# A change to a kernel

A Trainium2 kernel in Tile for eight cores. Each change is traced through the code before it is run; then its result is given, and at the end why.

## The inputs

From the reference program:

~~~python
kernel_name = 'mk_xattn_ffn_d1_seqx_r8_dc7007'
~~~

The reference program's inputs, by name, type and shape, before any split over the cores:

~~~text
x: bfloat16 [32, 64, 256]
ctx_2048: bfloat16 [32, 64, 256]
L0_xattn_Wq: bfloat16 [64, 64]
L0_xattn_bq: bfloat16 [64]
L0_xattn_Wk: bfloat16 [64, 64]
L0_xattn_bk: bfloat16 [64]
L0_xattn_Wv: bfloat16 [64, 64]
L0_xattn_bv: bfloat16 [64]
L0_xattn_Wo: bfloat16 [64, 64]
L0_xattn_bo: bfloat16 [64]
L0_ffn_w1: bfloat16 [704, 256]
L0_ffn_w2: bfloat16 [256, 704]
L0_ffn_w3: bfloat16 [704, 256]
~~~

## The kernel

This version passes the check below.

~~~python
import math
import ml_dtypes
import numpy as np
import concourse.bass as bass
import concourse.tile as tile
from concourse import mybir
F32 = mybir.dt.float32
BF16 = mybir.dt.bfloat16
F16 = mybir.dt.float16
ALU = mybir.AluOpType
ACTF = mybir.ActivationFunctionType
AX = mybir.AxisListType
NH, KC, T, C = 8, 8, 256, 64
HID = 704
HS = HID // 8
EPS = 1e-5
def input_shard_spec():
    ax = ("core_a", "core_b", "hbm")
    return {
        "x": (ax, None, None),
        "ctx_2048": (ax, None, None),
        "L0_ffn_w1": (ax, None),
        "L0_ffn_w3": (ax, None),
        "L0_ffn_w2": (None, ax),
    }
def _consts():
    inv = 1.0 / (10000.0 ** (np.arange(0, KC, 2, dtype=np.float32) / KC))
    ang = np.arange(T, dtype=np.float32)[None, :] * inv[:, None]
    cos, sin = np.cos(ang), np.sin(ang)
    r = np.arange(128) % 32
    f = r % 4
    qt = np.where((r < 16)[:, None], cos[f], sin[f])
    kt = np.where(((r // 8) % 2 == 0)[:, None], cos[f], sin[f])
    tabs = np.concatenate([qt, kt], axis=1).astype(np.float16)
    sel = np.zeros((2, 64, 256), np.float32)
    for h in range(NH):
        for rr in range(32):
            col = h * 32 + rr
            j = rr % 8
            for which in range(2):
                plain = (rr < 16) if which == 0 else ((rr // 8) % 2 == 0)
                if plain:
                    sel[which, h * 8 + j, col] = 1.0
                elif j < 4:
                    sel[which, h * 8 + j + 4, col] = -1.0
                else:
                    sel[which, h * 8 + j - 4, col] = 1.0
    pack = np.zeros((128, 1024), np.uint16)
    pack[0:64, 0:256] = sel[0].astype(ml_dtypes.bfloat16).view(np.uint16)
    pack[64:128, 0:256] = sel[1].astype(ml_dtypes.bfloat16).view(np.uint16)
    pack[:, 256:768] = tabs.view(np.uint16)
    pack[:, 768:896] = np.eye(128, dtype=np.float32).astype(ml_dtypes.bfloat16).view(np.uint16)
    pack[:, 896:1024] = np.eye(128, dtype=np.float16).view(np.uint16)
    return pack.view(ml_dtypes.bfloat16)
def kernel(tc, ins, outs):
    nc = tc.nc
    out = outs[0]
    pack_d = nc.inline_tensor(_consts(), "const_pack")
    ET = mybir.EngineType
    with (
        tc.sbuf_pool(name="cst", bufs=1) as cst,
        tc.sbuf_pool(name="wk", bufs=2) as wk,
        tc.sbuf_pool(name="pp", bufs=6) as ppool,
        tc.psum_pool(name="ps", bufs=1) as ps,
        tc.psum_pool(name="pj", bufs=2) as pjp,
        tc.psum_pool(name="pso", bufs=1) as pso,
        tc.psum_pool(name="pss", bufs=2) as pss,
    ):
        xs = cst.tile([128, 2, T], BF16, name="xs")
        cs = cst.tile([128, 2, T], BF16, name="cs")
        pack = cst.tile([128, 1024], BF16, name="pack")
        wqk = cst.tile([128, 64], BF16, name="wqk")
        wvo = cst.tile([64, 2, 64], BF16, name="wvo")
        bqk = cst.tile([128, 1], BF16, name="bqk")
        bvo = cst.tile([128, 2], BF16, name="bvo")
        w13 = cst.tile([HS, 2, 256], BF16, name="w13")
        w2s = cst.tile([128, 2, HS], BF16, name="w2s")
        wmine = cst.tile([128, 608], BF16, name="wmine")
        wall = cst.tile([128, 8, 608], BF16, name="wall")
        wsum = cst.tile([128, 4], F32, name="wsum")
        wsums = cst.tile([128, 8, 4], F32, name="wsums")
        every = [cst.tile([128, 8, T], BF16, name=f"every{p}") for p in range(2)]
        mine = [cst.tile([128, T], BF16, name=f"mine{p}") for p in range(2)]
        cc_ctx = tc.collective(
            replica_groups=[list(range(8))],
            shared_outs=[wsums[:], wall[:], every[0][:], every[1][:]],
            sems=4,
        )
        def col(n):
            return ins[f"L0_xattn_{n}"][:].rearrange("(a b) -> a b", b=1)
        sel = pack[:, 0:256]
        tabs = pack[:, 256:768].bitcast(F16).rearrange("q (a t) -> q a t", a=2)
        idb = pack[:, 768:896]
        idh = pack[:, 896:1024].bitcast(F16)
        mhalf = cst.tile([128, 1], F32, name="mhalf")
        phalf = cst.tile([128, 1], F32, name="phalf")
        ones = cst.tile([128, 128], F32, name="ones")
        scr = cst.tile([128, 1], F32, name="scr")
        wrm = cst.tile([128, 512], BF16, name="wrm")
        v9 = [cst.tile([128, 2, NH, 9], BF16, name=f"v9_{b}") for b in range(4)]
        woT = cst.tile([128, 128], F16, name="woT")
        poall = pso.tile([128, 2, 2, NH, 9], F32, name="poall")
        wqs = cst.tile([128, 256], F16, name="wqs")
        wks = cst.tile([128, 256], BF16, name="wks")
        wvT = cst.tile([128, 64], BF16, name="wvT")
        bias = cst.tile([128, 4], F32, name="bias")
        bo2 = cst.tile([128, 1], F32, name="bo2")
        wm = cst.tile([128, 3], F32, name="wm")
        wsc = cst.tile([128, 3], F32, name="wsc")
        xn = [cst.tile([128, T], F16, name=f"xn{p}") for p in range(2)]
        on = [cst.tile([128, 2, 128], F16, name=f"on{p}") for p in range(2)]
        S2 = (EPS / 127.0) ** 2
        def loads():
            nc.sync.dma_start(out=xs[:], in_=ins["x"].rearrange("(p a) c t -> (a c) p t", a=2))
            nc.scalar.dma_start(out=pack[:, 0:768], in_=pack_d[:, 0:768])
            nc.sync.dma_start(out=wqk[0:64, :], in_=ins["L0_xattn_Wq"][:, :])
            nc.sync.dma_start(out=cs[:], in_=ins["ctx_2048"].rearrange("(p a) c t -> (a c) p t", a=2))
            nc.sync.dma_start(out=bqk[0:64, :], in_=col("bq"))
            nc.sync.dma_start(out=w13[:, 0, :], in_=ins["L0_ffn_w1"][:, :])
            nc.sync.dma_start(out=w13[:, 1, :], in_=ins["L0_ffn_w3"][:, :])
            nc.sync.dma_start(out=w2s[:], in_=ins["L0_ffn_w2"].rearrange("(k q) h -> q k h", q=128))
            nc.sync.dma_start(out=pack[:, 768:1024], in_=pack_d[:, 768:1024])
            nc.sync.dma_start(out=wvo[:, 0, :], in_=ins["L0_xattn_Wv"][:, :])
            nc.sync.dma_start(out=wvo[:, 1, :], in_=ins["L0_xattn_Wo"][:, :])
            nc.gpsimd.dma_start(out=wqk[64:128, :], in_=ins["L0_xattn_Wk"][:, :])
            nc.gpsimd.dma_start(out=bqk[64:128, :], in_=col("bk"))
        def loads2():
            for i, n in enumerate(("bv", "bo")):
                for d in range(2):
                    nc.gpsimd.dma_start(out=bvo[d * 64 : d * 64 + 64, i : i + 1], in_=col(n))
        def fills():
            nc.vector.memset(wrm[:], 0.0)
            nc.vector.memset(mhalf[:], -0.5)
            nc.vector.memset(phalf[:], 0.5)
            nc.scalar.activation(out=scr[:], in_=mhalf[:], func=ACTF.Exp)
            nc.vector.memset(ones[:], 1.0)
            nc.vector.memset(wsum[:], 0.0)
            for b in range(4):
                nc.vector.memset(v9[b][:], 1.0)
            nc.vector.memset(wmine[:], 0.0)
            nc.vector.memset(woT[:], 0.0)
        def ln_stats(src, nm):
            st = wk.tile([128, 6], F32, name="st" + nm)
            mv = wk.tile([128, 2], F32, name="mv" + nm)
            nc.vector.bn_stats(out=st[:], in_=src)
            nc.vector.bn_aggr(out=mv[:], in_=st[:])
            return mv
        def ln1_a(p):
            mv = ln_stats(xs[:, p, :], "1")
            ve = wk.tile([128, 1], F32, name="ve1")
            rs = wk.tile([128, 1], F32, name="rs1")
            nc.vector.tensor_scalar(out=ve[:], in0=mv[:, 1:2], scalar1=EPS, scalar2=None, op0=ALU.add)
            nc.gpsimd.tensor_tensor(out=rs[:], in0=ve[:], in1=mhalf[:], op=ALU.pow)
            return mv, rs
        def ln1_b(p, mv, rs, eng):
            eng.tensor_scalar(out=xn[p][:], in0=xs[:, p, :], scalar1=mv[:, 0:1], scalar2=rs[:], op0=ALU.subtract, op1=ALU.mult)
        def warm(dst, n):
            for _ in range(n):
                nc.tensor.matmul(dst, lhsT=wrm[:, 0:128], rhs=wrm[:, 0 : dst.shape[-1]], start=True, stop=True)
        def prep_w(which):
            w = slice(which * 64, which * 64 + 64)
            pq = pjp.tile([128, 256], F32, name="pq", tag="j")
            for d in range(2):
                nc.tensor.matmul(pq[d * 64 : d * 64 + 64, :], lhsT=wqk[w, :], rhs=sel[w, :], start=True, stop=True)
            nc.scalar.activation(out=(wks if which else wqs)[:], in_=pq[:], func=ACTF.Copy)
        def prep_b():
            pb = [ps.tile([128, 2], F32, name="pb0", tag="m")[:], poall[:, 0, 0, 0, 0:2]]
            for which in range(2):
                w = slice(which * 64, which * 64 + 64)
                for j in range(2):
                    nc.tensor.matmul(pb[which][:, j : 1 + j], lhsT=sel[w, j * 128 : j * 128 + 128], rhs=bqk[w, :], start=True, stop=True)
                nc.vector.tensor_copy(out=bias[:, which * 2 : which * 2 + 2], in_=pb[which])
        def prep_vo():
            pvo = ps.tile([128, 512], F32, name="pvo", tag="m")
            for d in range(2):
                nc.tensor.matmul(pvo[d * 64 : d * 64 + 64, 0:64], lhsT=wvo[:, 0, :], rhs=idb[0:64, 0:64], start=True, stop=True)
                nc.tensor.matmul(pvo[d * 64 : d * 64 + 64, 64:128], lhsT=wvo[:, 1, :], rhs=idb[0:64, 0:64], start=True, stop=True)
            nc.vector.tensor_copy(out=wvT[:], in_=pvo[:, 0:64])
            for d in range(2):
                s = slice(d * 64, d * 64 + 64)
                nc.vector.tensor_copy(out=woT[s, s], in_=pvo[s, 64:128])
        def prep_bo():
            pbo = ps.tile([128, 512], F32, name="pbo", tag="m")
            nc.tensor.matmul(pbo[:, 0:1], lhsT=woT[:], rhs=bvo[:, 0:1], start=True, stop=True)
            nc.vector.tensor_tensor(out=bo2[:], in0=pbo[:, 0:1], in1=bvo[:, 1:2], op=ALU.add)
        strips = [[[cst.tile([128, 2, T], F16, name=f"st{p}{w}{j}") for j in range(2)] for w in range(2)] for p in range(2)]
        def rope_mm(b, which, j):
            p, a = b // 2, b % 2
            s = slice(a * 64, a * 64 + 64)
            pj = pjp.tile([128, T], F32, name="pj", tag="j")
            src = cs[s, p, :] if which else xn[p][s, :]
            nc.tensor.matmul(pj[:], lhsT=(wks if which else wqs)[s, j * 128 : j * 128 + 128], rhs=src, start=True, stop=True)
            def finish():
                nc.vector.scalar_tensor_tensor(
                    out=strips[p][which][j][:, a], in0=pj[:], scalar=bias[:, which * 2 + j : which * 2 + j + 1],
                    in1=tabs[:, which, :], op0=ALU.add, op1=ALU.mult,
                )
            return finish
        def rope(b, which, j):
            rope_mm(b, which, j)()
        def rope2(p, which, j):
            fs = [rope_mm(2 * p + a, which, j) for a in range(2)]
            for f in fs:
                f()
        def vproj(b):
            p, a = b // 2, b % 2
            s = slice(a * 64, a * 64 + 64)
            pv = ps.tile([128, 2, 64], F32, name="pv", tag="m")
            for st in range(2):
                nc.tensor.matmul(pv[:, st, :], lhsT=cs[s, p, st * 128 : st * 128 + 128], rhs=wvT[s, :], start=True, stop=True)
            nc.vector.tensor_copy(
                out=v9[b][:, :, :, 0:8].rearrange("q a h c -> q (a h) c"),
                in_=pv[:].rearrange("q a (h c) -> q (a h) c", c=8),
            )
        pS, pe = {}, {}
        def scores(e):
            b, hp = e // 4, e % 4
            pS[e] = pss.tile([128, 2, 2, T], F32, name="pS", tag="s")
            for st in range(2):
                for hh in range(2):
                    h = hp * 2 + hh
                    j, r = h // 4, slice((h % 4) * 32, (h % 4) * 32 + 32)
                    nc.tensor.matmul(
                        pS[e][:, hh, st, :], lhsT=strips[b // 2][1][j][r, b % 2, st * 128 : st * 128 + 128],
                        rhs=strips[b // 2][0][j][r, b % 2, :], start=True, stop=True, tile_position=((h % 4) * 32, 0),
                    )
        def expo(e):
            pe[e] = ppool.tile([128, 2, 2, T], BF16, name="pe")
            nc.scalar.activation(out=pe[e][:], in_=pS[e][:], func=ACTF.Exp, scale=1.0 / math.sqrt(KC))
        def pv_mm(e):
            b, hp = e // 4, e % 4
            for hh in range(2):
                h = hp * 2 + hh
                for tt in range(2):
                    for st in range(2):
                        nc.tensor.matmul(
                            poall[:, b % 2, tt, h, :], lhsT=pe[e][:, hh, st, tt * 128 : tt * 128 + 128],
                            rhs=v9[b][:, st, h, :], start=st == 0, stop=st == 1,
                        )
        def normalise(b):
            p, a = b // 2, b % 2
            po = poall[:, a]
            rd = wk.tile([128, 16], F32, name="rd")
            nc.vector.reciprocal(out=rd[:], in_=po.rearrange("q a h c -> q (a h) c")[:, :, 8])
            for tt in range(2):
                nc.vector.tensor_tensor(
                    out=on[p][:, tt, a * 64 : a * 64 + 64].rearrange("q (h c) -> q h c", c=8),
                    in0=po[:, tt, :, 0:8],
                    in1=rd[:, tt * 8 : tt * 8 + 8].unsqueeze(2).broadcast_to([128, 8, 8]), op=ALU.mult,
                )
        def absmax(dst, src):
            nc.vector.tensor_reduce(out=dst, in_=src, axis=AX.X, op=ALU.max, apply_absolute_value=True)
        class Ffn:
            def __init__(f, p, aux):
                f.p, f.aux = p, aux
                def t(n, w, dt=F32, np_=128):
                    return cst.tile([np_, w], dt, name=f"{n}_{p}")
                f.oT = t("oT", T, F16)
                f.x1, f.xc, f.xq = t("x1", T), t("xc", T), t("xq", T, F16)
                f.ve, f.se, f.rse, f.am, f.ac, f.ra, f.isx = (t(n, 1) for n in ("ve", "se", "rse", "am", "ac", "ra", "isx"))
                f.c0, f.c1, f.rc, f.ec, f.t0, f.t1, f.rh, f.c2 = (t(n, 1) for n in ("c0", "c1", "rc", "ec", "t0", "t1", "rh", "c2"))
                f.xqT = cst.tile([128, 2, 128], BF16, name=f"xqT_{p}")
                f.g, f.mg = t("g", HID), t("mg", 2)
                f.th = [t(f"th{ch}", 352) for ch in range(2)]
                f.hq = t("hq", HID, F16)
                f.hqT = cst.tile([HS, 8, 128], BF16, name=f"hqT_{p}")
                f.p13, f.pth = {}, {}
            def o_tr(f, pool, tag):
                f.pt = pool.tile([128, 2, 128], F16, name="ptO", tag=tag)
                for tt in range(2):
                    nc.tensor.transpose(f.pt[:, tt, :], on[f.p][:, tt, :], idh)
            def o_evac(f, act):
                src = f.pt[:].rearrange("q a b -> q (a b)")
                if act:
                    nc.scalar.activation(out=f.oT[:], in_=src, func=ACTF.Copy)
                else:
                    nc.vector.tensor_copy(out=f.oT[:], in_=src)
            def proj(f):
                f.px = pjp.tile([128, T], F32, name="px", tag="j")
                nc.tensor.matmul(f.px[:], lhsT=woT[:], rhs=f.oT[:], start=True, stop=True)
            def norm_a(f):
                nc.vector.scalar_tensor_tensor(out=f.x1[:], in0=f.px[:], scalar=bo2[:], in1=xs[:, f.p, :], op0=ALU.add, op1=ALU.add)
                mv = ln_stats(f.x1[:], "2")
                nc.vector.tensor_scalar(out=f.ve[:], in0=mv[:, 1:2], scalar1=EPS, scalar2=S2, op0=ALU.add, op1=ALU.mult)
                nc.gpsimd.tensor_tensor(out=f.se[:], in0=f.ve[:], in1=phalf[:], op=ALU.pow)
                f.aux.tensor_scalar(out=f.xc[:], in0=f.x1[:], scalar1=mv[:, 0:1], scalar2=None, op0=ALU.subtract)
            def norm_b(f):
                absmax(f.am[:], f.xc[:])
                nc.vector.tensor_scalar(out=f.ac[:], in0=f.am[:], scalar1=1.0 / 127.0, scalar2=f.se[:], op0=ALU.mult, op1=ALU.max)
                nc.vector.reciprocal(out=f.ra[:], in_=f.ac[:])
                f.aux.tensor_scalar(out=f.xq[:], in0=f.xc[:], scalar1=f.ra[:], scalar2=1536.0, op0=ALU.mult, op1=ALU.add)
                nc.vector.reciprocal(out=f.rse[:], in_=f.se[:])
                nc.gpsimd.tensor_scalar(out=f.isx[:], in0=f.ac[:], scalar1=f.rse[:], scalar2=EPS / 127.0, op0=ALU.mult, op1=ALU.mult)
                nc.gpsimd.tensor_tensor(out=f.c0[:], in0=f.isx[:], in1=wm[:, 0:1], op=ALU.mult)
                nc.gpsimd.tensor_tensor(out=f.c1[:], in0=f.isx[:], in1=wm[:, 1:2], op=ALU.mult)
            def x_tr(f):
                f.ptx = ps.tile([128, 2, 128], F16, name="ptx", tag="m")
                for dk in range(2):
                    nc.tensor.transpose(f.ptx[:, dk, :], f.xq[:, dk * 128 : dk * 128 + 128], idh)
            def x_evac(f):
                nc.vector.tensor_scalar(out=f.xqT[:], in0=f.ptx[:], scalar1=-1536.0, scalar2=None, op0=ALU.add)
            def bounds(f):
                nc.vector.reciprocal(out=f.rc[:], in_=f.c1[:])
                nc.gpsimd.tensor_scalar(out=f.ec[:], in0=f.rc[:], scalar1=EPS / 127.0, scalar2=None, op0=ALU.mult)
            def mm1(f, ch, which):
                if ch not in f.p13:
                    f.p13[ch] = pss.tile([128, 2, 512], F32, name=f"p13_{ch}", tag="s")
                for dk in range(2):
                    o = which * 176 + dk * 88
                    nc.tensor.matmul(
                        f.p13[ch][:, which, 0:352], lhsT=f.xqT[:, dk, :], rhs=wall[:, ch * 4 : ch * 4 + 4, o : o + 88],
                        start=dk == 0, stop=dk == 1,
                    )
            def silu(f, ch):
                nc.scalar.activation(out=f.th[ch][:], in_=f.p13[ch][:, 0, 0:352], func=ACTF.Silu, scale=f.c0[:])
            def gate(f, ch):
                nc.vector.tensor_tensor(out=f.g[:, ch * 352 : ch * 352 + 352], in0=f.th[ch][:], in1=f.p13[ch][:, 1, 0:352], op=ALU.mult)
            def gmax(f, ch):
                absmax(f.mg[:, ch : ch + 1], f.g[:, ch * 352 : ch * 352 + 352])
            def scale_a(f):
                nc.vector.tensor_scalar(out=f.t0[:], in0=f.mg[:, 0:1], scalar1=1.0 / 127.0, scalar2=f.ec[:], op0=ALU.mult, op1=ALU.max)
            def scale_b(f):
                nc.vector.tensor_scalar(out=f.t1[:], in0=f.mg[:, 1:2], scalar1=1.0 / 127.0, scalar2=f.t0[:], op0=ALU.mult, op1=ALU.max)
                nc.vector.reciprocal(out=f.rh[:], in_=f.t1[:])
            def hquant(f, ch, act):
                o = slice(ch * 352, ch * 352 + 352)
                if act:
                    nc.scalar.activation(out=f.hq[:, o], in_=f.g[:, o], func=ACTF.Copy, scale=f.rh[:], bias=1536.0)
                else:
                    nc.vector.tensor_scalar(out=f.hq[:, o], in0=f.g[:, o], scalar1=f.rh[:], scalar2=1536.0, op0=ALU.mult, op1=ALU.add)
            def c2s(f):
                nc.gpsimd.tensor_tensor(out=f.t0[:], in0=f.t1[:], in1=f.c1[:], op=ALU.mult)
                nc.gpsimd.tensor_tensor(out=f.c2[:], in0=f.t0[:], in1=wm[:, 2:3], op=ALU.mult)
            def h_tr(f, ch):
                f.pth[ch] = pjp.tile([HS, 4, 128], F16, name="pth", tag="j")
                for k in range(4):
                    kk = ch * 4 + k
                    nc.tensor.transpose(f.pth[ch][:, k, :], f.hq[:, kk * HS : kk * HS + HS], idh)
            def h_evac(f, ch, act):
                dst = f.hqT[:, ch * 4 : ch * 4 + 4, :]
                if act:
                    nc.scalar.activation(out=dst, in_=f.pth[ch][:], func=ACTF.Copy, bias=-1536.0)
                else:
                    nc.vector.tensor_scalar(out=dst, in0=f.pth[ch][:], scalar1=-1536.0, scalar2=None, op0=ALU.add)
            def mm2(f, ch):
                if ch == 0:
                    f.py = ps.tile([128, T], F32, name="py", tag="m")
                for k in range(ch * 4, ch * 4 + 4):
                    nc.tensor.matmul(f.py[:], lhsT=f.hqT[:, k, :], rhs=wall[0:HS, k, 352:608], start=k == 0, stop=k == 7)
            def out(f):
                nc.vector.scalar_tensor_tensor(out=mine[f.p][:], in0=f.py[:], scalar=f.c2[:], in1=f.x1[:], op0=ALU.mult, op1=ALU.add)
        def wsum_local(cc):
            junk = wk.tile([128, 256], BF16, name="junk")
            for i in range(2):
                nc.scalar.activation(out=junk[0:HS, :], in_=w13[:, i, :], func=ACTF.Abs, accum_out=wsum[0:HS, i : i + 1])
            nc.scalar.activation(out=junk[:, 0:176], in_=w2s[:].rearrange("q a b -> q (a b)"), func=ACTF.Abs, accum_out=wsum[:, 2:3])
            inc = cc.remote_dma_broadcast_einops(wsums[:], wsum[:], remote_sem=cc.sems[0], repeat="R p f -> S p R f")
            cc.wait_inc(cc.sems[0], inc, acquire=[wsums[:]])
        def wquant(cc):
            pw = ps.tile([128, 512], F32, name="pw", tag="m")
            nc.tensor.matmul(pw[:, 0:32], lhsT=ones[:], rhs=wsums[:].rearrange("q r f -> q (r f)"), start=True, stop=True)
            wt = wk.tile([128, 3], F32, name="wt")
            nc.vector.tensor_reduce(out=wt[:], in_=pw[:, 0:32].rearrange("q (r f) -> q f r", f=4)[:, 0:3, :], axis=AX.X, op=ALU.add)
            nc.vector.tensor_scalar(out=wm[:], in0=wt[:], scalar1=1.0 / (HID * 256), scalar2=EPS, op0=ALU.mult, op1=ALU.max)
            nc.vector.reciprocal(out=wsc[:], in_=wm[:])
            yield
            for i in range(2):
                nc.gpsimd.tensor_scalar(out=w13[:, i, :], in0=w13[:, i, :], scalar1=wsc[0:HS, i : i + 1], scalar2=192.0, op0=ALU.mult, op1=ALU.add)
            f2 = w2s[:].rearrange("q a b -> q (a b)")
            nc.gpsimd.tensor_scalar(out=f2, in0=f2, scalar1=wsc[:, 2:3], scalar2=192.0, op0=ALU.mult, op1=ALU.add)
            yield
            f13 = w13[:].rearrange("q a b -> q (a b)")
            nc.vector.tensor_scalar(out=f13, in0=f13, scalar1=193.0, scalar2=191.0, op0=ALU.min, op1=ALU.max)
            nc.vector.tensor_scalar(out=f2, in0=f2, scalar1=193.0, scalar2=191.0, op0=ALU.min, op1=ALU.max)
            yield
            pt = ps.tile([128, 1024], BF16, name="ptw", tag="m")
            for i in range(2):
                for dk in range(2):
                    o = i * 176 + dk * 88
                    nc.tensor.transpose(pt[:, o : o + 88], w13[:, i, dk * 128 : dk * 128 + 128], idb[0:HS, 0:HS])
            for dk in range(2):
                nc.tensor.transpose(pt[0:HS, 352 + dk * 128 : 352 + dk * 128 + 128], w2s[:, dk, :], idb)
            nc.vector.tensor_scalar(out=wmine[:, 0:352], in0=pt[:, 0:352], scalar1=-192.0, scalar2=None, op0=ALU.add)
            nc.vector.tensor_scalar(out=wmine[0:HS, 352:608], in0=pt[0:HS, 352:608], scalar1=-192.0, scalar2=None, op0=ALU.add)
            inc = cc.remote_dma_broadcast_einops(wall[:], wmine[:], remote_sem=cc.sems[1], repeat="R p f -> S p R f")
            cc.wait_inc(cc.sems[1], inc, acquire=[wall[:]])
            yield
        def gather(cc, p):
            inc = cc.remote_dma_broadcast_einops(every[p][:], mine[p][:], remote_sem=cc.sems[2 + p], repeat="R p f -> S p R f")
            cc.wait_inc(cc.sems[2 + p], inc, acquire=[every[p][:]])
            dst = out.rearrange("(r p a) c t -> p (a c) r t", p=2, a=2)
            nc.sync.dma_start(out=dst[p], in_=every[p][:])
        with cc_ctx as cc, tc.manual_schedule(engines={ET.PE, ET.Activation, ET.DVE, ET.Pool, ET.SP}):
            loads()
            fills()
            wd = pss.tile([128, 512], F32, name="pw0", tag="s")[:]
            wh = wd[:, 0:256]
            warm(wd, 6)
            st0 = ln1_a(0)
            loads2()
            prep_w(0)
            warm(wh, 2)
            prep_w(1)
            ln1_b(0, *st0, nc.vector)
            warm(wh, 1)
            prep_b()
            q0 = rope_mm(0, 0, 0)
            warm(wh, 1)
            k0 = rope_mm(0, 1, 0)
            q0()
            k0()
            warm(wd, 2)
            q1 = rope_mm(0, 0, 1)
            warm(wd, 1)
            scores(0)
            scores(1)
            k1 = rope_mm(0, 1, 1)
            q1()
            k1()
            wsum_local(cc)
            expo(0)
            expo(1)
            prep_vo()
            vproj(0)
            rope(1, 0, 0)
            rope(1, 1, 0)
            wq = wquant(cc)
            f0 = Ffn(0, nc.gpsimd)
            f1 = Ffn(1, nc.vector)
            def ln1():
                ln1_b(1, *ln1_a(1), nc.gpsimd)
            R = lambda *a: (lambda: rope(*a))
            R2 = lambda *a: (lambda: rope2(*a))
            WQ = lambda: next(wq)
            V = lambda b: (lambda: vproj(b))
            N = lambda b: (lambda: normalise(b))
            P = lambda e: (lambda: pv_mm(e))
            side = {
                0: [P(0), R(1, 0, 1), R(1, 1, 1)],
                1: [P(1), ln1, V(1)],
                2: [P(2), R2(1, 1, 0)],
                3: [P(3), WQ],
                4: [P(4), N(0), R2(1, 0, 0), WQ],
                5: [P(5), prep_bo, R2(1, 1, 1), WQ],
                6: [P(6), WQ, V(2)],
                7: [P(7), R2(1, 0, 1)],
                8: [P(8), N(1), V(3)],
                9: [P(9), lambda: f0.o_tr(ps, "m"), lambda: f0.o_evac(False)],
                10: [P(10), f0.proj],
                11: [P(11), f0.norm_a],
                12: [P(12), N(2), f0.norm_b],
                13: [P(13)],
                14: [P(14), f0.x_tr, f0.x_evac, f0.bounds, lambda: f0.mm1(0, 0), lambda: f0.mm1(0, 1)],
                15: [],
            }
            for e in range(16):
                if e + 2 < 16:
                    scores(e + 2)
                    expo(e + 2)
                for f in side[e]:
                    f()
            pv_mm(15)
            f0.mm1(1, 0)
            normalise(3)
            f1.o_tr(ps, "m")
            f0.mm1(1, 1)
            f1.o_evac(True)
            f1.proj()
            f0.silu(0)
            f0.silu(1)
            f1.norm_a()
            f0.gate(0)
            f1.norm_b()
            f1.x_tr()
            f0.gate(1)
            f1.x_evac()
            f0.gmax(0)
            f0.gmax(1)
            f1.mm1(0, 0)
            f1.mm1(0, 1)
            f1.mm1(1, 0)
            f1.mm1(1, 1)
            f0.scale_a()
            f0.scale_b()
            f1.silu(0)
            f0.hquant(0, False)
            f0.c2s()
            f0.h_tr(0)
            f1.bounds()
            f1.gate(0)
            f1.silu(1)
            f0.hquant(1, True)
            f0.h_tr(1)
            f1.gmax(0)
            f1.gate(1)
            f0.h_evac(0, True)
            f0.h_evac(1, True)
            f1.gmax(1)
            f1.scale_a()
            f1.scale_b()
            f0.mm2(0)
            f0.mm2(1)
            f1.hquant(0, False)
            f1.hquant(1, True)
            f1.c2s()
            f0.out()
            gather(cc, 0)
            f1.h_tr(0)
            f1.h_tr(1)
            f1.h_evac(0, False)
            f1.h_evac(1, True)
            f1.mm2(0)
            f1.mm2(1)
            f1.out()
            gather(cc, 1)
~~~

## The check

Each version is built for the chip and then run in the instruction-level simulator with its race detector on. The run must end, and the outputs must be finite and agree with the reference within bounds. A version can fail by a data race, a semaphore race, a deadlock, NaN or inf, wrong values, a read of memory that it has not written, or a refusal by the build. The simulator fills memory that was never written with NaN and refuses most reads of bytes that still belong to an earlier tile. Tile gives a tile its slot at its first write; tiles of one tag take their slots in the order in which the code first writes them, while other ready work may be reordered; a deadlock over slots is found when the kernel is built.

## Change 1, to the kernel above

~~~diff
--- before.py
+++ after.py
@@ -409,12 +409,11 @@
             k0 = rope_mm(0, 1, 0)
             q0()
             k0()
-            warm(wd, 2)
+            warm(wd, 1)
             q1 = rope_mm(0, 0, 1)
-            warm(wd, 1)
+            k1 = rope_mm(0, 1, 1)
             scores(0)
             scores(1)
-            k1 = rope_mm(0, 1, 1)
             q1()
             k1()
             wsum_local(cc)
@@ -436,22 +435,22 @@
             N = lambda b: (lambda: normalise(b))
             P = lambda e: (lambda: pv_mm(e))
             side = {
-                0: [P(0), R(1, 0, 1), R(1, 1, 1)],
-                1: [P(1), ln1, V(1)],
-                2: [P(2), R2(1, 1, 0)],
-                3: [P(3), WQ],
-                4: [P(4), N(0), R2(1, 0, 0), WQ],
-                5: [P(5), prep_bo, R2(1, 1, 1), WQ],
-                6: [P(6), WQ, V(2)],
-                7: [P(7), R2(1, 0, 1)],
-                8: [P(8), N(1), V(3)],
-                9: [P(9), lambda: f0.o_tr(ps, "m"), lambda: f0.o_evac(False)],
-                10: [P(10), f0.proj],
-                11: [P(11), f0.norm_a],
-                12: [P(12), N(2), f0.norm_b],
-                13: [P(13)],
-                14: [P(14), f0.x_tr, f0.x_evac, f0.bounds, lambda: f0.mm1(0, 0), lambda: f0.mm1(0, 1)],
-                15: [],
+                0: [],
+                1: [P(0), R(1, 0, 1), R(1, 1, 1)],
+                2: [P(1), ln1, V(1)],
+                3: [P(2), R2(1, 1, 0)],
+                4: [P(3), R2(1, 1, 1)],
+                5: [P(4), N(0), WQ],
+                6: [P(5), R2(1, 0, 0), WQ],
+                7: [P(6), R2(1, 0, 1), V(2)],
+                8: [P(7), WQ, prep_bo],
+                9: [P(8), N(1), V(3), lambda: f0.o_tr(ps, "m")],
+                10: [P(9), lambda: f0.o_evac(False), f0.proj, WQ],
+                11: [P(10), f0.norm_a],
+                12: [P(11), f0.norm_b],
+                13: [P(12), N(2), f0.x_tr, f0.x_evac, f0.bounds],
+                14: [P(13)],
+                15: [P(14), lambda: f0.mm1(0, 0), lambda: f0.mm1(0, 1), lambda: P(15)()],
             }
             for e in range(16):
                 if e + 2 < 16:
@@ -459,17 +458,17 @@
                     expo(e + 2)
                 for f in side[e]:
                     f()
-            pv_mm(15)
+            nc.scalar.activation(out=scr[:], in_=mhalf[:], func=ACTF.Silu)
             f0.mm1(1, 0)
             normalise(3)
             f1.o_tr(ps, "m")
             f0.mm1(1, 1)
-            f1.o_evac(True)
+            f1.o_evac(False)
             f1.proj()
             f0.silu(0)
             f0.silu(1)
+            f0.gate(0)
             f1.norm_a()
-            f0.gate(0)
             f1.norm_b()
             f1.x_tr()
             f0.gate(1)
~~~

### Trace

1. The hunks, in order.
 - Prologue: `warm(wd, 2)` becomes `warm(wd, 1)` and the later `warm(wd, 1)` goes. `k1 = rope_mm(0, 1, 1)` moves ahead of `scores(0)`, touching tag "j" (2 slots) and tag "s" (2 slots).
 - `side`: every entry is redistributed. `P(e)` shifts one trip later. The ropes, `WQ`, `prep_bo`, `V`, `N` and the f0 steps move. It touches `strips`, `v9`, `poall`, and tags "m", "j", "s" and "pe".
 - Tail: `pv_mm(15)` moves into `side[15]`. A `Silu` on `scr` is added, `f1.o_evac(True)` becomes `False`, and `f0.gate(0)` moves ahead of `f1.norm_a()`.

2. Prologue, tag "j". Could three `pj` tiles be live with two slots? `q0()` and `k0()` read the first two before `q1` and `k1` are written. `q1`'s tile and `k1`'s tile then take the two slots, and `q1()` and `k1()` read them. `scores(0)` and `scores(1)` write only tag "s" between them. They read `strips[0][*][0]` at a=0, which `q0()` and `k0()` wrote. This closes. `wd` on tag "s" is last written by the single remaining `warm(wd, 1)`, before `scores(1)` takes its slot.

3. Ropes against scores. The loop runs `scores(e + 2)` first, then `side[e]`. With b = e//4 and hp = e%4, j is 0 for hp 0,1 and 1 for hp 2,3. `scores` reads `strips[b // 2][1][j]` as lhsT and `strips[b // 2][0][j]` as rhs.
 - Trip 0, `scores(2)`: b=0, j=1. `q1()` and `k1()` wrote both before the loop.
 - Trip 2, `scores(4)`: b=1, j=0. `rope(1, 0, 0)` and `rope(1, 1, 0)` stand before the loop.
 - Trip 4, `scores(6)`: b=1, j=1. `R(1, 0, 1)` and `R(1, 1, 1)` are in `side[1]`. Fine.

4. Trip 6 is the first use of pair p=1. `scores(8)` has b=2, hp=0, h=0,1, j=0. Its lhsT is `strips[1][1][0][r, 0, ...]`, written by `R2(1, 1, 0)` in `side[3]`. Its rhs is `strips[1][0][0][r, 0, :]`. Who writes that? Only `rope2(1, 0, 0)`, whose two `finish` calls write `strips[p][which][j][:, a]` with p=1, which=0, j=0. In the changed dict that call is in `6: [P(5), R2(1, 0, 0), WQ]`.

5. Order within trip 6: `scores(8)`, `expo(8)`, then `P(5)`, then `R2(1, 0, 0)`. The matmul that reads `strips[1][0][0]` is therefore written in the code before any instruction that writes the tile. Before the change, `R2(1, 0, 0)` stood in `side[4]`, two trips earlier.

6. Could dependency tracking put the write first? It follows the access history in traced order. At `scores(8)` there is no writer in that history, so no read-after-write edge is made. The later `scalar_tensor_tensor` can only be ordered after the read. The whole body is also under `tc.manual_schedule` with PE and DVE listed. No earlier alias supplies bytes: each strip has its own name `st{p}{w}{j}`, so `st100` is a tile of its own in a one-buffer pool, with no fill in `fills()`. The read is of a tile with no first write and hence no slot contents.

7. Remaining scores. `scores(9)` in trip 7 comes after the write. `scores(10)` in trip 8 needs `R2(1, 1, 1)` (`side[4]`) and `R2(1, 0, 1)` (`side[7]`), both earlier. `scores(12)` in trip 10 uses the a=1 halves, written by the same `R2` calls. Only `scores(8)` is too early. `ln1` in `side[2]` writes `xn[1]` before `R2(1, 0, 0)` reads it.

8. `pe` tiles. At trip e, the live ones are e-1 through e+2, since `P(e-1)` follows `expo(e+2)`. That is four against `bufs=6`. `side[15]` runs `P(14)` and then `P(15)`. All sixteen are consumed.

9. `poall` halves. `P(8)` in `side[9]` first overwrites half 0, while `N(0)` is in `side[5]`, after `P(3)` in `side[4]`. `N(1)` in `side[9]` follows `P(7)` in `side[8]`, and `P(12)` comes in `side[13]`. `N(2)` in `side[13]` follows `P(11)` in `side[12]`. `normalise(3)` follows `P(15)`. `v9`: `V(1)` at 2 precedes `P(4)` at 5, `V(2)` at 7 precedes `P(8)`, and `V(3)` at 9 precedes `P(12)`. All close.

10. `WQ` runs in trips 5, 6, 8 and 10: four steps, which matches the four `yield` lines. `wall` is filled by the last one, before `f0.mm1` in trip 15. `bo2` from `prep_bo` at 8 precedes `norm_a` at 11, and `wm` from `WQ` at 5 precedes `norm_b` at 12.

11. Tag "m" has one slot. In trip 9, `V(3)`'s `pv` is evacuated before `o_tr` writes `ptO`. `o_evac` in trip 10 reads it before `WQ` takes the slot for `ptw`. `f0.x_tr` and `f0.x_evac` are adjacent. No cycle is found. Tag "s": `p13_0` takes the slot of `pS[14]`, and `p13_1` that of `pS[15]`, both already read by `expo`.

12. Tail. The added `Silu` reads the filled `mhalf` and writes `scr`, both fp32 in SBUF. `f1.o_evac(False)` is a vector copy of PSUM F16 into SBUF F16, and the PSUM page permits VectorE reads of any dtype. `f0.gate(0)` follows `f0.silu(0)`, its source of `th`.

13. Weighing. One fault is certain on every schedule: `scores(8)` reads `strips[1][0][0]` before `R2(1, 0, 0)` writes it. The other moved pieces close. The forecast is a stop at that read of never-written memory, ahead of any NaN carried on to `expo(8)` and the outputs.

Verdict before the run: it reads memory that it has not written, or goes out of bounds (chance of passing: 3 in 100).

### Result

The version read memory that it had not written, or went out of bounds.

~~~text
concourse.bass_interp.WorkerFailure: Worker process crashed during simulation: 1 (exit code 1), 2 (exit code 1), 3 (exit code 1), 4 (exit code 1), 5 (exit code 1), 6 (exit code 1), 7 (exit code 1)
Worker 1 raised RuntimeError: Attempt to read data for sbuf tensor st100_158 (id: 48) accessed memory that's uninitialized
(The other workers' errors are in this exception's `raised`, and on stderr.)
~~~

## Trying a fix

Steps 4 and 5 of the trace found this fault. The message's tensor `st100_158` is `strips[1][0][0]`, the rhs of `scores(8)` in trip 6. Its only writer, `R2(1, 0, 0)`, must finish its place in the order by `side[5]`, so the call belongs there.

~~~diff
--- before.py
+++ after.py
@@ -441,6 +441,6 @@
                 3: [P(2), R2(1, 1, 0)],
                 4: [P(3), R2(1, 1, 1)],
-                5: [P(4), N(0), WQ],
-                6: [P(5), R2(1, 0, 0), WQ],
+                5: [P(4), N(0), R2(1, 0, 0), WQ],
+                6: [P(5), WQ],
                 7: [P(6), R2(1, 0, 1), V(2)],
                 8: [P(7), WQ, prep_bo],
~~~

Both halves of `strips[1][0][0]` are now written in trip 5, before `scores(8)`, and `ln1` has filled `xn[1]` in trip 2. The two `pj` tiles fit the two slots of tag "j", since each earlier rope has been read. The four `WQ` steps keep their trips. The remaining risk is a fault in the rearranged tail or slots that the first stop hid, but recounting tags "m", "s" and "pe" shows none. Chance of passing: 92 in 100.

The patched version passed the check.

The pass confirms that writing both halves in trip 5 cures the fault, and that no second fault was hidden behind it in the simulator. Nothing was run on a chip. The patch adds no more order than the read needs. Trip 5 now holds the rope beside `N(0)` and `WQ`, so one placement of the change is given up. `side[4]`, where the call stood originally, would also come after `ln1` and before `scores(8)`.

## Why change 1 failed

The rule comes from the code: the loop issues `scores(e + 2)` before `side[e]`, so side work that feeds `scores(n)` must stand in trip n-3 or earlier. For `scores(8)` that is trip 5. The original `side[4]` kept one trip to spare, and the changed `side[6]` was one trip too late.

A chip would be harmed too (not run). No edge makes the matmul wait for the later DVE write, so it would take leftover SBUF bytes as rotated queries for heads 0 and 1 of b=2.

The trace in hindsight. The forecast of the trace was right. Steps 4 and 5 decided it, and the message confirms the tile that step 6 named. The recount agrees: four `WQ` calls for four `yield` lines, and four live `pe` tiles against six. The patched version keeps every other placement of the change, so its pass supports their closure in the simulator. It settles nothing about a chip.

To carry over. When side work is redistributed over a software-pipelined loop that issues `scores(e + 2)` before `side[e]`, list for each scores call the writers of both operands and check that they stand before that call, in an earlier trip or ahead of the loop, most of all where the tile pair changes.
